# A change to a kernel

A Trainium2 kernel in raw Bass. Each change is traced through the code before it is run; then its result is given, and at the end why.

## The inputs

From the reference program:

~~~python
kernel_name = 'mk_xattn_seq_d2_seqx_r4_78b9ad'
~~~

The reference program's inputs, by name, type and shape:

~~~text
x: float32 [16, 128, 512]
ctx_2048: float32 [16, 128, 512]
L0_xattn_ln1_w: float32 [512]
L0_xattn_ln1_b: float32 [512]
L0_xattn_ln2_w: float32 [512]
L0_xattn_ln2_b: float32 [512]
L0_xattn_maa_x: float32 [512]
L0_xattn_maa_w1: float32 [512, 160]
L0_xattn_maa_w2: float32 [5, 32, 512]
L0_xattn_maa_stack: float32 [5, 512]
L0_xattn_time_decay: float32 [512]
L0_xattn_decay_w1: float32 [512, 64]
L0_xattn_decay_w2: float32 [64, 512]
L0_xattn_faaaa: float32 [32, 16]
L0_xattn_Wr: float32 [512, 512]
L0_xattn_Wk: float32 [512, 512]
L0_xattn_Wv: float32 [512, 512]
L0_xattn_Wg: float32 [512, 512]
L0_xattn_Wo: float32 [512, 512]
L0_xattn_gn_w: float32 [512]
L0_xattn_gn_b: float32 [512]
L0_xattn_ffn_maa_k: float32 [512]
L0_xattn_ffn_maa_r: float32 [512]
L0_xattn_ffn_Wk: float32 [512, 512]
L0_xattn_ffn_Wr: float32 [512, 512]
L0_xattn_ffn_Wv: float32 [512, 512]
L1_xattn_ln1_scale: float32 [512]
L1_xattn_ln1_offset: float32 [512]
L1_xattn_wq1: float32 [512, 2048]
L1_xattn_bq1: float32 [2048]
L1_xattn_wk1: float32 [512, 2048]
L1_xattn_bk1: float32 [2048]
L1_xattn_wv1: float32 [512, 2048]
L1_xattn_bv1: float32 [2048]
L1_xattn_wo1: float32 [2048, 512]
L1_xattn_bo1: float32 [512]
L1_xattn_bias_k1: float32 [1, 1, 16, 128]
L1_xattn_bias_v1: float32 [1, 1, 16, 128]
L1_xattn_ln2_scale: float32 [512]
L1_xattn_ln2_offset: float32 [512]
L1_xattn_wq2: float32 [512, 2048]
L1_xattn_bq2: float32 [2048]
L1_xattn_wk2: float32 [512, 2048]
L1_xattn_bk2: float32 [2048]
L1_xattn_wv2: float32 [512, 2048]
L1_xattn_bv2: float32 [2048]
L1_xattn_wo2: float32 [2048, 512]
L1_xattn_bo2: float32 [512]
L1_xattn_bias_k2: float32 [1, 1, 16, 128]
L1_xattn_bias_v2: float32 [1, 1, 16, 128]
L1_xattn_ln_mlp_scale: float32 [512]
L1_xattn_ln_mlp_offset: float32 [512]
L1_xattn_w_fc1: float32 [512, 2048]
L1_xattn_b_fc1: float32 [2048]
L1_xattn_w_fc2: float32 [2048, 512]
L1_xattn_b_fc2: float32 [512]
~~~

## The kernel

This version passes the check below. Parts that the changes do not touch are left out, as marked.

~~~python
import math
from contextlib import ExitStack
import numpy as np
import concourse.bass as bass
from concourse import mybir
ALU = mybir.AluOpType
ACT = mybir.ActivationFunctionType
AX = mybir.AxisListType.X
F32 = mybir.dt.float32
FR = mybir.dt.float32r
P = 128
B, L, E = 16, 128, 512
EC = E // P
NQ = B // 4
QT = 4 * L
# ... lines 16 to 20 left out
LORA = 32
# ... lines 22 to 24 left out
VEC = {n: i * EC for i, n in enumerate(VEC_NAMES)}
NV = len(VEC_NAMES) * EC
class Steps:
    def __init__(self, engine, sem, base=0):
        self.engine, self.sem, self.base, self.n = engine, sem, base, 0
# ... lines 30 to 45 left out
def layernorm_dve(v, x4, xn4, stats, mv, std, rstd, bn_done, stats_ready, std_ready, xn0_ready, n, link):
# ... lines 47 to 49 left out
    for b in range(4):
        v.tensor_scalar(xn4[:, b, :], x4[:, b, :], mv[:, b, 0:1], rstd[:, b:b + 1], ALU.subtract,
                        ALU.mult).then_inc(xn0_ready, 1)
def time_mix(nc, io, x2):
    J = 6
    MIX = [None, 1, 3, 0, 2, 4]
    STEPS = 32
    with ExitStack() as ctx:
# ... lines 58 to 66 left out
        def sem(n):
            return ctx.enter_context(nc.semaphore("tm_" + n))
        vec = sb("vec", [P, NV])
# ... lines 70 to 74 left out
        pick_k = sb("pick_k", [P, P + HS - 1])
        spread_v = sb("spread_v", [P, HS, P], FR)
        prev = sb("prev", [P, EC, B])
        eps = sb("eps", [P, 1])
        rest = sb("rest", [1, 1])
        w_hi = sb("w_hi", [P, 5, EC, E], FR)
        w_lo = sb("w_lo", [P, 5, EC, E], FR)
        lora1 = (sb("lora1_hi", [P, EC, 160], FR), sb("lora1_lo", [P, EC, 160], FR))
        dec1 = (sb("dec1_hi", [P, EC, 64], FR), sb("dec1_lo", [P, EC, 64], FR))
        lora2 = sb("lora2", [P, E])
        lora2p = sb("lora2p", [96, 4, E], FR)
        dec2 = sb("dec2", [64, E])
        xq, v_hi = shared("xq", [P, 4, E], "v_hi", [P, EC, QT])
        stats = sb("stats", [P, 4, 6])
        mv = sb("mv", [P, 4, 2])
        std = sb("std", [P, 4])
        rstd = sb("rstd", [P, 4])
        s0 = sb("s0", [P, EC, HS, 4])
        xn = sb("xn", [P, EC, 4, L + 1])
        sx = sb("sx", [P, EC, QT])
        xf = sb("xf", [P, EC, QT])
        x_hi = sb("x_hi", [P, EC, QT], FR)
        x_lo = sb("x_lo", [P, EC, QT], FR)
        h5 = sb("h5", [P, QT])
        ew = sb("ew", [P, QT])
        grs = sb("grs", [P, P])
        wd = sb("wd", [P, EC, 4, L])
        rr, h5_split = shared("rr", [P, EC, QT], "h5_split", [P, 4, QT])
        kk, kk_fr = shared("kk", [P, EC, 4, L + 1], "y_hi", [P, EC, 4, L + 1])
        vv_at = nc.sbuf_base
        vv, vv_fr = shared("vv", [P, EC, 4, L + 1], "y_lo", [P, EC, 4, L + 1])
        packed = nc.alloc_sbuf_tensor_at("tm_packed", [96, 4, QT], FR, offset=vv_at)
        gg, v_lo = shared("gg", [P, EC, QT], "v_lo", [P, EC, QT])
        pj = [ps("pj0", [P, QT]), ps("pj1", [P, QT])]
        mx = [ps("mx0", [P, QT]), ps("mx1", [P, QT])]
        vb = ps("vb", [P, 4, QT])
        first_in, const_in = sem("first_in"), sem("const_in")
        rr_in, gg_in, spread_in = sem("rr_in"), sem("gg_in"), sem("spread_in")
        w_hi_ready, w_ready = sem("w_hi_ready"), sem("w_ready")
        x_in = [sem("x_in%d" % b) for b in range(2)]
        quad_in, x2_out, res_added = sem("quad_in"), sem("x2_out"), sem("res_added")
        ready, pad_ready = sem("ready"), sem("pad_ready")
        ln_step, stats_ready, std_ready, xn0_ready = sem("ln_step"), sem("stats_ready"), sem("std_ready"), sem("xn0_ready")
        xnT_full, xn_ready, sx_ready = sem("xnT_full"), sem("xn_ready"), sem("sx_ready")
        xf_ready, hi_ready, split_ready, x_used = sem("xf_ready"), sem("hi_ready"), sem("split_ready"), sem("x_used")
# ... lines 120 to 126 stand in the diff
        rs_ready, rs_used, att_ready = sem("rs_ready"), sem("rs_used"), sem("att_ready")
        g_full, g_ready = sem("g_full"), sem("g_ready")
        cent_full, cent_out, var_full, gstd_ready = sem("cent_full"), sem("cent_out"), sem("var_full"), sem("gstd_ready")
        grstd_ready, unpacked = sem("grstd_ready"), sem("unpacked")
        y_ready, y_hi_ready, y_split_ready, wo_full = sem("y_ready"), sem("y_hi_ready"), sem("y_split_ready"), sem("wo_full")
        def flat(tile):
            return tile[:, :, :, :].rearrange("p a b c -> p (a b c)")[:, 0:4 * QT].rearrange("p (a b) -> p a b", a=4)
        def quad3(ap):
            return ap.rearrange("p (b t) -> p b t", b=4)
        state = [flat(xn)[:, 0:2, :], flat(xn)[:, 2:4, :]]
        prod = [xf[:, 0:2, :], xf[:, 2:4, :], sx[:, 0:2, :], sx[:, 2:4, :]]
        y_hi = kk_fr[:, :, :, 1:L + 1]
        y_lo = vv_fr[:, :, :, 1:L + 1]
        dh = h5[0:64, :]
        h4 = ew[0:LORA, :]
        xnT = [pj[0], pj[1], mx[0], mx[1]]
        raw_lora1 = sx[:, 0:2, :].rearrange("p a b -> p (a b)")[:, 0:640].rearrange("p (c m) -> p c m", c=EC)
        raw_dec1 = sx[:, 2, 0:256].rearrange("p (c m) -> p c m", c=EC)
        raw_spread = flat(kk).rearrange("p a b -> p (a b)")
        raw_lora2 = wd[:].rearrange("p c b t -> p c (b t)")[0:96, :, :]
        FIRST = (("vec", vec), ("ident", ident), ("prev1", prev))
        CONSTS = (("head_sum", head_sum), ("centre", centre), ("head_mean4", head_mean4), ("unpack", unpack), ("pick_k", pick_k), ("dec2", dec2))
        N_CONST = 16 * (len(CONSTS) + 1)
        block = ctx.enter_context(nc.Block())
        def x_used_wait(engine, q, j, c):
            if c < EC - 1:
                engine.wait_ge(x_used, q * 15 + (j * 3 + c + 1))
            elif j == 0:
                engine.wait_ge(lora_full, q * 3 + 2)
            elif j == 1:
                engine.wait_ge(lora_full, q * 3 + 3)
            else:
                engine.wait_ge(f_full, q * 12 + (j - 1) * 4)
        def quads(engine, quad):
            quad(0, True, False)
            with engine.Fori(1, NQ - 1) as q:
                quad(q, False, False)
            quad(NQ - 1, False, True)
        @block.sync
        def _(sp):
            def load_x(q, b):
                sp.dma_start(xq[:, b, :], io["x"][bass.ds(q * 4 + b, 1)].rearrange("a t e -> (a t) e")).then_inc(x_in[b // 3], 16)
            for b in range(4):
                load_x(0, b)
            for name, tile in FIRST:
                sp.dma_start(tile[:], io[name]).then_inc(first_in, 16)
            sp.dma_start(raw_lora1, io["lora1"]).then_inc(first_in, 16)
            sp.dma_start(raw_dec1, io["dec1"]).then_inc(first_in, 16)
            sp.dma_start(rr[:], io["l0w"][0]).then_inc(rr_in, 16)
            sp.dma_start(lora2[:], io["lora2"][0:P, :]).then_inc(const_in, 16)
            sp.dma_start(raw_lora2, io["lora2r"]).then_inc(spread_in, 16)
            sp.dma_start(gg[:], io["l0w"][1]).then_inc(gg_in, 16)
# ... lines 179 to 186 stand in the diff
                        sp.dma_start(gg[:], io["l0w"][j]).then_inc(gg_in, 16)
                if not last:
                    for b in range(4):
                        sp.wait_ge(vb_full, q * STEPS + 8 * (b + 1))
                        load_x(q + 1, b)
                sp.wait_ge(rs_used, q * STEPS + STEPS)
                sp.dma_start(rr[:], io["x"][bass.ds(q * 4, 4)].rearrange("b t e -> t b e")).then_inc(quad_in, 16)
                sp.wait_ge(res_added, q * 4 + 4)
                sp.dma_start(x2[bass.ds(q * 4, 4)].rearrange("b t e -> t b e"), rr[:]).then_inc(x2_out, 16)
            quads(sp, quad)
            sp.wait_ge(x2_out, NQ * 16 + 16)
        @block.gpsimd
# ... lines 199 to 209 stand in the diff
                    gp.tensor_tensor(x_lo[:, c, :], xf[:, c, :], x_hi[:, c, :], ALU.subtract).then_inc(split_ready, 1)
            lo(0, 0)
            gp.wait_ge(w_ready, 4)
            gp.memset(wd[:], 0.0).then_inc(ready, 1)
# ... lines 214 to 226 stand in the diff
                gp.memset(vv[:, :, :, 0:1], 0.0).then_inc(pad_ready, 1)
                gp.wait_ge(w_hi_ready, 6)
                gp.memset(kk[:, :, :, 0:1], 1.0).then_inc(pad_ready, 1)
                lo(q, J - 1)
                gp.wait_ge(split_ready, (q + 1) * (4 * J))
                for t in range(STEPS):
                    if t in (2, 3):
                        gp.wait_ge(bonus_full, q * 4 + (2 * t - 2))
                    if t >= 4:
                        gp.wait_ge(rs_used, q * STEPS + (t - 3))
                    gp.wait_ge(scanned, q * (3 * STEPS) + 3 * (t + 1))
                    g = t // 8
                    gp.tensor_tensor(prod[t % 4], state[t % 2], rr[:, g:g + 1, :].broadcast_to([P, 2, QT]), ALU.mult).then_inc(rs_ready, 1)
        @block.scalar
        def _(act):
            def split_w(j):
                if j == 0:
                    act.wait_ge(rr_in, 16)
                    raw = rr
                else:
                    act.wait_ge(gg_in, j * 16)
                    raw = gg
                act.activation(w_hi[:, j], raw[:], ACT.Copy).then_inc(w_hi_ready, 1)
            def roots(q):
                act.wait_ge(stats_ready, q + 1)
                act.activation(std[:, :], mv[:, :, 1], ACT.Sqrt, bias=eps[:]).then_inc(std_ready, 1)
            def quad(q, first, last):
                def hi(j, c):
                    act.wait_ge(xf_ready, q * (4 * J) + (4 * j + c + 1))
                    if j > 0:
                        x_used_wait(act, q, j - 1, c)
                    elif not first:
                        act.wait_ge(g_full, q * 4)
                    act.activation(x_hi[:, c, :], xf[:, c, :], ACT.Copy).then_inc(hi_ready, 1)
                def decay(f):
                    act.wait_ge(decay_full, q * 4 + (f + 1))
                    if first and f == 0:
                        act.wait_ge(ready, 2)
                    if f > 0:
                        act.wait_ge(decay_out, q * 8 + 2 * f)
                    else:
                        act.wait_ge(hl_lo, q * 2 + 2)
                    col = VEC["time_decay"] + f
                    act.activation(ew[:], pj[(1 + f) % 2][:], ACT.Exp, bias=vec[:, col:col + 1]).then_inc(decay_out, 1)
                    act.wait_ge(decay_out, q * 8 + (2 * f + 1))
                    act.activation(wd[:, f, :, 1:L], quad3(ew[:])[:, :, 0:L - 1], ACT.Exp, scale=-1.0).then_inc(decay_out, 1)
                def evacuate(j, f):
                    act.wait_ge(f_full, q * 12 + ((j - 2) * 4 + f + 1))
                    if j == 2:
                        if f == 0:
                            act.wait_ge(pack_in[0], q * 48 + 48)
                            act.wait_ge(pack_in[1], q * 144 + 144)
                        ins = act.activation(rr[:, f, :], vb[:, f, :], ACT.Copy)
                    elif j == 3:
                        ins = act.activation(kk[:, f, :, 1:L + 1], quad3(vb[:, f, :]), ACT.Copy)
                    else:
                        ins = act.activation(vv[:, f, :, 1:L + 1], quad3(vb[:, f, :]), ACT.Copy)
                    ins.then_inc(f_free, 1)
                def value_hi(c):
                    act.wait_ge(f_free, q * 12 + (8 + c + 1))
                    act.activation(quad3(v_hi[:, c, :]), vv[:, c, :, 0:L], ACT.Copy).then_inc(v_hi_ready, 1)
                def normalised(c):
                    act.wait_ge(xnT_full, q * 4 + (c + 1))
                    act.activation(xn[:, c, :, 1:L + 1], quad3(xnT[c][:]), ACT.Identity,
                                   bias=vec[:, VEC["ln1_b"] + c:VEC["ln1_b"] + c + 1],
                                   scale=vec[:, VEC["ln1_w"] + c:VEC["ln1_w"] + c + 1]).then_inc(xn_ready, 1)
                def gate(f):
                    act.wait_ge(g_full, q * 4 + (f + 1))
                    act.activation(gg[:, f, :], pj[1][:], ACT.Silu).then_inc(g_ready, 1)
                def square(f):
                    act.wait_ge(cent_full, q * 4 + (f + 1))
                    act.activation(ew[:], mx[f % 2][:], ACT.Square).then_inc(cent_out, 1)
                    w = VEC["gn_w"] + f
                    act.activation(vv[:, f, :, 1:L + 1], quad3(mx[f % 2][:]), ACT.Identity, scale=vec[:, w:w + 1]).then_inc(cent_out, 1)
                def deviation(f):
                    act.wait_ge(var_full, q * 4 + (f + 1))
                    act.activation(grs[:], pj[0][:, 0:P], ACT.Sqrt, bias=eps[:]).then_inc(gstd_ready, 1)
                def gated_hi(f):
                    act.wait_ge(y_ready, q * 8 + (2 * f + 2))
                    act.activation(y_hi[:, f], vv[:, f, :, 1:L + 1], ACT.Copy).then_inc(y_hi_ready, 1)
                normalised(0)
                normalised(1)
                hi(0, 0)
                normalised(2)
                hi(0, 1)
                normalised(3)
                hi(0, 2)
                hi(0, 3)
                act.wait_ge(lora_full, q * 3 + 1)
                act.activation(h5[:], pj[0][:], ACT.Tanh).then_inc(lora_out, 1)
                act.wait_ge(lora_full, q * 3 + 2)
                act.activation(h4, pj[1][0:LORA, :], ACT.Tanh).then_inc(lora_out, 1)
                act.wait_ge(lora_out, q * 3 + 1)
                act.wait_ge(x2_out, q * 16 + 16)
                act.activation(h5_split[:, 0, :], h5[:], ACT.Copy).then_inc(hl_hi, 1)
                act.wait_ge(lora_out, q * 3 + 2)
                act.activation(h5_split[0:LORA, 2, :], h4, ACT.Copy).then_inc(hl_hi, 1)
# ... lines 324 to 326 left out
                for c in range(EC):
                    hi(1, c)
# ... lines 329 to 332 left out
                for c in range(3):
                    hi(2, c)
                act.wait_ge(lora_full, q * 3 + 3)
                act.wait_ge(hl_lo, q * 2 + 1)
                act.activation(dh, pj[0][0:64, :], ACT.Tanh).then_inc(lora_out, 1)
                hi(2, 3)
                if first:
                    split_w(2)
                for j in range(2, 5):
                    for c in range(3):
                        hi(j + 1, c)
# ... lines 344 to 350 left out
                    hi(j + 1, 3)
# ... lines 352 to 381 left out
            act.wait_ge(ready, 1)
            roots(0)
            split_w(0)
            act.wait_ge(first_in, 16 * (len(FIRST) + 2))
            quads(act, quad)
        @block.vector
        def _(v):
            def split_w(j):
                v.wait_ge(w_hi_ready, (3, 5, 7, 8, 9)[j])
                v.tensor_tensor(w_lo[:, j], (gg if j else rr)[:], w_hi[:, j], ALU.subtract).then_inc(w_ready, 1)
            def norm_stats(q, b):
                if b == 0:
                    v.wait_ge(x_in[0], q * 48 + 48)
                elif b == 3:
                    v.wait_ge(x_in[1], q * 16 + 16)
                v.bn_stats(stats[:, b, :], xq[:, b, :]).then_inc(ln_step, 1)
            def norm_aggregate(q):
                v.wait_ge(ln_step, q * 5 + 4)
                v.memset(rstd[:, :], 1.0)
                for b in range(4):
                    ins = v.bn_aggr(mv[:, b, :], stats[:, b, :])
                ins.then_inc(stats_ready, 1)
            def norm_apply(q):
                v.wait_ge(std_ready, q + 1)
                v.reciprocal(rstd[:, :], std[:, :]).then_inc(ln_step, 1)
                v.wait_ge(ln_step, q * 5 + 5)
                for b in range(4):
                    v.tensor_scalar(xf[:, b, :], xq[:, b, :], mv[:, b, 0:1], rstd[:, b:b + 1], ALU.subtract,
                                    ALU.mult).then_inc(xn0_ready, 1)
            def quad(q, first, last):
                def value_lo(c):
                    v.wait_ge(v_hi_ready, q * 4 + (c + 1))
                    v.tensor_tensor(quad3(v_lo[:, c, :]), vv[:, c, :, 0:L], quad3(v_hi[:, c, :]), ALU.subtract).then_inc(v_split_ready, 1)
                def bonus(c):
                    v.wait_ge(bonus_full, q * 4 + (c + 1))
                    v.wait_ge(v_split_ready, q * 4 + (c + 1))
                    v.tensor_tensor(vv[:, c, :, 1:L + 1], quad3((pj[0], pj[1], mx[1], pj[0])[c][:]), vv[:, c, :, 1:L + 1],
                                    ALU.mult).then_inc(bonus_used, 1)
                def add_bonus(f):
                    v.wait_ge(rs_used, q * STEPS + 8 * (f + 1))
                    v.wait_ge(bonus_used, q * 4 + (f + 1))
                    v.tensor_tensor(vv[:, f, :, 1:L + 1], quad3(mx[f % 2][:]), vv[:, f, :, 1:L + 1], ALU.add).then_inc(att_ready, 1)
                def inverse(f):
                    v.wait_ge(gstd_ready, q * 4 + (f + 1))
                    v.reciprocal(grs[:], grs[:]).then_inc(grstd_ready, 1)
# ... lines 427 to 437 stand in the diff
                    v.tensor_tensor(y_lo[:, f], vv[:, f, :, 1:L + 1], y_hi[:, f], ALU.subtract).then_inc(y_split_ready, 1)
                v.tensor_copy(xn[:, :, :, 0], prev[:, :, bass.ds(q * 4, 4)]).then_inc(sx_ready, 1)
                v.wait_ge(sx_ready, q * 5 + 1)
                for c in range(EC):
                    v.wait_ge(xn_ready, q * 4 + (c + 1))
                    v.tensor_tensor(quad3(sx[:, c, :]), xn[:, c, :, 0:L], xn[:, c, :, 1:L + 1], ALU.subtract).then_inc(sx_ready, 1)
                    if c == 0:
                        v.wait_ge(xnT_full, q * 4 + 4)
                    m = VEC["maa_x"] + c
                    v.wait_ge(sx_ready, q * 5 + (c + 2))
                    v.scalar_tensor_tensor(out=quad3(xf[:, c, :]), in0=quad3(sx[:, c, :]), scalar=vec[:, m:m + 1],
                                           in1=xn[:, c, :, 1:L + 1], op0=ALU.mult, op1=ALU.add).then_inc(xf_ready, 1)
                v.wait_ge(hl_hi, q * 2 + 1)
                v.tensor_tensor(h5_split[:, 1, :], h5[:], h5_split[:, 0, :], ALU.subtract).then_inc(hl_lo, 1)
                v.wait_ge(hl_hi, q * 2 + 2)
                v.tensor_tensor(h5_split[0:LORA, 3, :], h4, h5_split[0:LORA, 2, :], ALU.subtract).then_inc(hl_lo, 1)
                if first:
                    v.wait_ge(w_hi_ready, 4)
                    v.tensor_tensor(lora2p[32:64], raw_lora2[32:64], lora2p[32:64], ALU.subtract).then_inc(w_ready, 1)
                for j in range(1, J):
                    for c in range(EC):
                        s = VEC["stack%d" % MIX[j]] + c
# ... lines 460 to 469 stand in the diff
                for c in range(EC):
                    u = VEC["faaaa"] + c
                    v.scalar_tensor_tensor(out=quad3(sx[:, c, :]), in0=quad3(rr[:, c, :]), scalar=vec[:, u:u + 1],
                                           in1=kk[:, c, :, 1:L + 1], op0=ALU.mult, op1=ALU.mult).then_inc(ruk_ready, 1)
                value_lo(0)
                v.wait_ge(pad_ready, q * 2 + 2)
                v.wait_ge(decay_out, q * 8 + 8)
                for t in range(STEPS):
                    g = t // 8
                    pair = vb[:, 2 * (t % 2):2 * (t % 2) + 2, :]
                    pair4 = pair.rearrange("p d (b t) -> p d b t", b=4)
                    v.wait_ge(s0_set, q * STEPS + (t + 1))
                    v.tensor_tensor(pair4, pair4, kk[:, g:g + 1, :, 0:L].broadcast_to([P, 2, 4, L]), ALU.mult).then_inc(scanned, 1)
                    if t >= 2:
                        v.wait_ge(rs_ready, q * STEPS + (t - 1))
                    v.wait_ge(scanned, q * (3 * STEPS) + (3 * t + 1))
                    for d in range(2):
                        v.tensor_tensor_scan(state[t % 2][:, d, :], wd[:, g].rearrange("p b t -> p (b t)"), pair[:, d, :], 0.0,
                                             ALU.mult, ALU.add).then_inc(scanned, 1)
                    if t == 0:
                        bonus(0)
                    if 1 <= t <= 3:
                        value_lo(t)
                    if t in (2, 3):
                        bonus(t - 1)
                    if t == 5:
                        bonus(3)
                    for f in range(3):
                        if t == 8 * f + 10:
                            add_bonus(f)
                        if t == 8 * f + 14:
                            inverse(f)
                        if t == 8 * f + 15:
                            gated(f)
                        if t == 8 * f + 17:
                            gated_lo(f)
                if not last:
                    for b in range(3):
                        norm_stats(q + 1, b)
                gated_lo(2)
                add_bonus(3)
                if not last:
                    norm_stats(q + 1, 3)
                    norm_aggregate(q + 1)
                inverse(3)
                gated(3)
                gated_lo(3)
                if not last:
                    norm_apply(q + 1)
                v.wait_ge(quad_in, q * 32 + 32)
                for b in range(4):
                    v.wait_ge(wo_full, q * 4 + (b + 1))
                    v.tensor_tensor(rr[:, b, :], rr[:, b, :], vb[:, b, :], ALU.add).then_inc(res_added, 1)
            v.memset(std[:], 1.0)
            for b in range(4):
                norm_stats(0, b)
            norm_aggregate(0)
            v.wait_ge(w_hi_ready, 2)
            v.tensor_tensor(lora1[1][:], raw_lora1, lora1[0][:], ALU.subtract).then_inc(w_ready, 1)
            v.tensor_tensor(dec1[1][:], raw_dec1, dec1[0][:], ALU.subtract).then_inc(w_ready, 1)
            norm_apply(0)
            split_w(0)
            v.wait_ge(first_in, 16 * (len(FIRST) + 2))
            v.wait_ge(w_ready, 3)
            quads(v, quad)
        @block.tensor
        def _(pe):
            def quad(q, first, last):
                def mix(j, c):
                    if j >= J:
# ... lines 540 to 546 stand in the diff
                        if c == 0 and j == 2:
                            pe.wait_ge(pack_in[0], q * 48 + 48)
                        elif c == 0:
                            pe.wait_ge(pack_in[1], q * 144 + 144)
                        lhs, rhs = lora2p[:, j - 2, c * P:(c + 1) * P], packed[:, j - 2, :]
                    pe.matmul(mx[n % 2][:], lhs, rhs, start=True, stop=True).then_inc(mx_full, 1)
                def stage(j, c):
                    start, last_c = c == 0, c == EC - 1
                    if first and start:
                        pe.wait_ge(w_ready, (2, 2, 3, 5, 6)[j])
                    pe.wait_ge(split_ready, q * (4 * J) + (4 * j + c + 1))
                    x = (x_hi[:, c, :], x_lo[:, c, :])
                    if j == 0:
                        for k, rows in ((0, P), (1, LORA)):
                            ins = mm3(pe, pj[k][0:rows, :], [t[:, c, k * P:k * P + rows] for t in lora1], x, start, last_c)
                            if last_c:
                                ins.then_inc(lora_full, 1)
                    elif j == 1:
                        if start:
                            pe.wait_ge(lora_out, q * 3 + 1)
                        ins = mm3(pe, pj[0][0:64, :], [t[:, c, :] for t in dec1], x, start, last_c)
                        if last_c:
                            ins.then_inc(lora_full, 1)
                    else:
                        for f in range(EC):
                            if start and j > 2:
                                pe.wait_ge(f_free, q * 12 + ((j - 3) * 4 + f + 1))
                            elif start and not first and f == 0:
                                pe.wait_ge(res_added, q * 4)
                            ins = mm3(pe, vb[:, f, :], [t[:, j - 2, c, f * P:(f + 1) * P] for t in (w_hi, w_lo)], x, start, last_c)
                            if last_c:
                                ins.then_inc(f_full, 1)
                    if not last_c:
                        ins.then_inc(x_used, 1)
                def decay(f):
                    if f == 0:
                        pe.wait_ge(lora_out, q * 3 + 3)
                    elif f > 1:
                        pe.wait_ge(decay_out, q * 8 + (2 * f - 3))
                    pe.matmul(pj[(1 + f) % 2][:], dec2[:, f * P:(f + 1) * P], dh, start=True, stop=True).then_inc(decay_full, 1)
                def bonus(c):
                    pe.wait_ge(ruk_ready, q * 4 + (c + 1))
                    if c == 3:
                        pe.wait_ge(bonus_used, q * 4 + 1)
                    pe.matmul((pj[0], pj[1], mx[1], pj[0])[c][:], head_sum[:], sx[:, c, :], start=True, stop=True).then_inc(bonus_full, 1)
                def spread(t):
                    if t >= STEPS:
                        return
                    g = t // 8
                    if t % 8 == 0:
                        pe.wait_ge(v_split_ready, q * 4 + (g + 1))
                    if t < 2:
                        pe.wait_ge(f_free, q * 12 + (8 + 2 * t + 2))
                    else:
                        pe.wait_ge(scanned, q * (3 * STEPS) + 3 * (t - 1))
                    for e in range(2):
                        d = 2 * (t % 8) + e
                        pe.matmul(vb[:, 2 * (t % 2) + e, :], spread_v[:, d, :], v_hi[:, g, :], start=True, stop=False)
                        ins = pe.matmul(vb[:, 2 * (t % 2) + e, :], spread_v[:, d, :], v_lo[:, g, :], start=False, stop=True)
                    ins.then_inc(vb_full, 1)
                def accumulate(t):
                    g = t // 8
                    if t == 8:
                        pe.wait_ge(bonus_used, q * 4 + 3)
                    elif t % 8 == 0 and g >= 2:
                        pe.wait_ge(cent_out, q * 8 + (2 * g - 2))
                    pe.wait_ge(rs_ready, q * STEPS + (t + 1))
                    for e in range(2):
                        d = 2 * (t % 8) + e
                        ins = pe.matmul(mx[g % 2][:], pick_k[:, HS - 1 - d:HS - 1 - d + P], prod[t % 4][:, e, :], start=d == 0, stop=d == 15)
                    ins.then_inc(rs_used, 1)
                def gate(f, half):
                    if half == 0:
                        if f == 0:
                            pe.wait_ge(bonus_used, q * 4 + 2)
                            pe.wait_ge(split_ready, q * (4 * J) + 4 * J)
                        else:
                            pe.wait_ge(g_ready, q * 4 + f)
                        if first and f == 0:
                            pe.wait_ge(w_ready, 7)
                    for c in (2 * half, 2 * half + 1):
                        ins = mm3(pe, pj[1][:], [t[:, 3, c, f * P:(f + 1) * P] for t in (w_hi, w_lo)], (x_hi[:, c, :], x_lo[:, c, :]),
                                  c == 0, c == EC - 1)
                    if half == 1:
                        ins.then_inc(g_full, 1)
                def centred(f):
                    pe.wait_ge(att_ready, q * 4 + (f + 1))
                    pe.matmul(mx[f % 2][:], centre[:], vv[:, f, :, 1:L + 1], start=True, stop=True).then_inc(cent_full, 1)
                def variance(f):
                    pe.wait_ge(cent_out, q * 8 + (2 * f + 1))
# ... lines 637 to 643 stand in the diff
                def unpacks(f):
                    pe.wait_ge(grstd_ready, q * 4 + (f + 1))
                    for b in range(4):
                        ins = pe.matmul(pj[0][:, b * L:(b + 1) * L], unpack[:, b, :], grs[:], start=True, stop=True)
                    ins.then_inc(unpacked, 1)
                def output(c):
                    pe.wait_ge(y_split_ready, q * 4 + (c + 1))
                    for b in range(4):
                        ins = mm3(pe, vb[:, b, :], (y_hi[:, c, b, :], y_lo[:, c, b, :]),
                                  (w_hi[:, 4, c, :], w_lo[:, 4, c, :]), c == 0, c == EC - 1)
                        if c == EC - 1:
                            ins.then_inc(wo_full, 1)
                for b in range(4):
                    pe.wait_ge(xn0_ready, q * 4 + (b + 1))
                    for c in range(EC):
                        ins = pe.transpose(xnT[c][:, b * P:(b + 1) * P], xf[:, b, c * P:(c + 1) * P], ident[:])
                        if b == 3:
                            ins.then_inc(xnT_full, 1)
                for c in range(EC):
                    if c == 0:
                        pe.wait_ge(xn_ready, q * 4 + 2)
                    stage(0, c)
                if first:
                    pe.wait_ge(const_in, N_CONST)
                pe.wait_ge(lora_out, q * 3 + 1)
                pe.wait_ge(xn_ready, q * 4 + 4)
                for c in range(EC):
                    mix(1, c)
                if first:
                    pe.wait_ge(w_ready, 4)
                for j in range(1, 5):
                    if j > 1:
                        mix(j + 1, 0)
                        mix(j + 1, 1)
                    stage(j, 0)
                    if j == 2:
                        decay(0)
                    if j > 1:
                        mix(j + 1, 2)
                    stage(j, 1)
                    if j == 2:
                        decay(1)
                    if j == 1:
                        mix(2, 0)
                        mix(2, 1)
# ... lines 689 to 732 left out
def channel_mix(nc, io, x2, x3):
    with ExitStack() as ctx:
# ... lines 735 to 738 left out
        def sem(n):
            return ctx.enter_context(nc.semaphore("cm_" + n))
        vec = sb("vec", [P, NV])
# ... lines 742 to 754 left out
        xn = sb("xn", [P, EC, 4, L + 1])
        sx = sb("sx", [P, EC, QT])
        xf = [sb("xk", [P, EC, QT]), sb("xr", [P, EC, QT])]
# ... lines 758 to 770 left out
        sx_ready, xf_ready, hi_ready, split_ready = sem("sx_ready"), sem("xf_ready"), sem("hi_ready"), sem("split_ready")
# ... lines 772 to 777 left out
        def _(sp):
            sp.dma_start(xq[:], x2[0:4].rearrange("b t e -> t b e")).then_inc(x_in, 16)
            for tile, name in ((vec, "vec"), (ident, "ident"), (prev, "prev0")):
# ... lines 781 to 796 left out
        def _(gp):
            gp.memset(eps[:], EPS).then_inc(ready, 1)
            gp.memset(rest[:], 0.0).then_inc(x3_out, 16)
        @block.scalar
        def _(act):
# ... lines 802 to 807 left out
            def normalised(q):
                act.wait_ge(xnT_full, q + 1)
                for c in range(EC):
                    act.activation(xn[:, c, :, 1:L + 1], tr[:, c, :].rearrange("p (b t) -> p b t", b=4), ACT.Identity,
                                   bias=vec[:, VEC["ln2_b"] + c:VEC["ln2_b"] + c + 1],
                                   scale=vec[:, VEC["ln2_w"] + c:VEC["ln2_w"] + c + 1]).then_inc(xn_ready, 1)
            def mix_hi(q, j):
                for c in range(EC):
                    act.wait_ge(xf_ready, q * 8 + (4 * j + c + 1))
                    act.activation(x_hi[j][:, c, :], xf[j][:, c, :], ACT.Copy).then_inc(hi_ready, 1)
            def square(q):
# ... lines 819 to 821 left out
                for c in range(EC):
                    act.wait_ge(k2_ready, q * 4 + (c + 1))
                    act.activation(k2_hi[:, c, :], xf[0][:, c, :], ACT.Copy).then_inc(k2_hi_ready, 1)
# ... lines 825 to 848 left out
        def _(v):
# ... lines 850 to 860 left out
            def shift(q):
                v.tensor_copy(xn[:, :, :, 0], prev[:, :, bass.ds(q * 4, 4)]).then_inc(prev_ready, 1)
                v.wait_ge(prev_ready, q + 1)
                for c in range(EC):
                    v.wait_ge(xn_ready, q * 4 + (c + 1))
                    v.tensor_tensor(sx[:, c, :].rearrange("p (b t) -> p b t", b=4), xn[:, c, :, 0:L],
                                    xn[:, c, :, 1:L + 1], ALU.subtract).then_inc(sx_ready, 1)
            def mix(q, j, name):
                for c in range(EC):
                    v.wait_ge(sx_ready, q * 4 + (c + 1))
                    m = VEC[name] + c
                    v.scalar_tensor_tensor(out=xf[j][:, c, :].rearrange("p (b t) -> p b t", b=4),
                                           in0=sx[:, c, :].rearrange("p (b t) -> p b t", b=4), scalar=vec[:, m:m + 1],
                                           in1=xn[:, c, :, 1:L + 1], op0=ALU.mult, op1=ALU.add).then_inc(xf_ready, 1)
                for c in range(EC):
                    v.wait_ge(hi_ready, q * 8 + (4 * j + c + 1))
                    v.tensor_tensor(x_lo[j][:, c, :], xf[j][:, c, :], x_hi[j][:, c, :], ALU.subtract).then_inc(split_ready, 1)
            def square(q):
                for c in range(EC):
                    v.wait_ge(relu_ready, q * 4 + (c + 1))
                    v.tensor_tensor(xf[0][:, c, :], relu[:, c, :], relu[:, c, :], ALU.mult).then_inc(k2_ready, 1)
                for c in range(EC):
                    v.wait_ge(k2_hi_ready, q * 4 + (c + 1))
                    v.tensor_tensor(k2_lo[:, c, :], xf[0][:, c, :], k2_hi[:, c, :], ALU.subtract).then_inc(k2_split_ready, 1)
            def add(q):
                v.wait_ge(res_in, q * 16 + 16)
                for b in range(4):
                    v.wait_ge(gate_ready, q * 4 + (b + 1))
                    v.wait_ge(y_full, q * 4 + (b + 1))
                    v.tensor_tensor(gy[:, b, :], gate[:, b, :], mm[:, b, :], ALU.mult).then_inc(gated, 1)
                    v.wait_ge(gated, q * 4 + (b + 1))
                    v.tensor_tensor(xres[:, b, :], xres[:, b, :], gy[:, b, :], ALU.add).then_inc(added, 1)
# ... lines 893 to 901 left out
            with v.Fori(0, NQ - 1) as q:
# ... lines 903 to 908 left out
                add(q)
                mix(q + 1, 1, "ffn_maa_r")
            square(NQ - 1)
            add(NQ - 1)
# ... lines 913 to 958 left out
def cross_attend(nc, io, x3, out):
# ... lines 960 to 966 left out
    with ExitStack() as ctx:
# ... lines 968 to 971 left out
        def sem(n):
            return ctx.enter_context(nc.semaphore("ca_" + n))
        vec = sb("vec", [P, NV])
# ... lines 975 to 998 left out
        mxs = [sb("mx%d" % i, [P, 4]) for i in range(2)]
# ... lines 1000 to 1004 left out
        ps = ctx.enter_context(nc.psum_tensor("ca_ps", [P, 8, QT], F32))
# ... lines 1006 to 1068 left out
        def _(sp):
# ... lines 1070 to 1081 left out
            for tile, name in ((vec, "vec"), (ident, "ident"), (hv, "head_vec")):
# ... lines 1083 to 1127 left out
        def _(gp):
            gp.memset(eps[:], EPS).then_inc(ready, 1)
            def value_bias(i):
                gp.wait_ge(dv_in, 16 * (i + 1))
                if i > 0:
                    gp.wait_ge(v_out, i * 4)
                gp.tensor_tensor(dv[:], bvr[:, 0, :], bvr[:, 1, :], ALU.subtract).then_inc(dv_ready, 1)
            def add_bo(h, st, quad):
                gp.wait_ge(xn0_ready, ((h * 3 + st) * 2 + quad) * 4 + 4)
                for b in range(quad * 4, quad * 4 + 4):
                    ins = gp.tensor_tensor(xres[h][:, b, :], xres[h][:, b, :], bo[:, st, :], ALU.add)
                ins.then_inc(bo_added, 1)
            value_bias(0)
            gp.wait_ge(bo_in, 16)
# ... lines 1142 to 1153 left out
        def _(act):
# ... lines 1155 to 1186 left out
            def norm_hi(ln, st, quad):
                act.wait_ge(lnT_full, ln + 1)
                for c in (2, 3):
                    w, b_ = VEC["s%d" % (st + 1)] + c, VEC["o%d" % (st + 1)] + c
                    act.activation(lt[:, c, :], ps[:, LN_BANKS[c], :], ACT.Identity, bias=vec[:, b_:b_ + 1],
                                   scale=vec[:, w:w + 1]).then_inc(lh_act, 1)
# ... lines 1193 to 1325 left out
        def _(v):
# ... lines 1327 to 1338 left out
            def key_col(C, hd):
                v.wait_ge(k_full, C.n * 2 + (hd + 1))
                col = (C.st * 5 + HV["bias_k"]) * NH + hd
                v.tensor_scalar(kT[hd][:, :, L:KW], hv[:, bass.ds(C.g * 2 + col, 1)].rearrange("p (a b) -> p a b", b=1).broadcast_to([P, 4, 1]),
                                1.0, None, ALU.mult).then_inc(kcol, 1)
            def row_max(A, hd):
# ... lines 1345 to 1348 left out
                v.tensor_scalar(nbs[hd][:], mxs[hd][:], -SCALE, None, ALU.mult).then_inc(max_done, 1)
            def normalise(A, hd):
# ... lines 1351 to 1353 left out
                v.tensor_tensor(pr[hd][:, :, 0:L], pr[hd][:, :, 0:L],
                                rss[hd][:].rearrange("p (a b) -> p a b", b=1).broadcast_to([P, 4, L]), ALU.mult).then_inc(norm_done, 1)
            def context_lo(A, hd):
                v.wait_ge(ct_hi, A.n * 2 + (hd + 1))
                v.scalar_tensor_tensor(out=cT[hd][1][:], in0=ps[:, BANK_PV, :], scalar=head_col(A, "bias_v", hd),
                                       in1=cT[hd][0][:], op0=ALU.add, op1=ALU.subtract).then_inc(ct_split, 1)
            def add_output(U, b):
                v.wait_ge(bo_added, U.ln + 1)
                v.wait_ge(o_full, U.o * 4 + (b + 1))
                v.tensor_tensor(xres[U.h][:, U.quad * 4 + b, :], xres[U.h][:, U.quad * 4 + b, :], ps[:, BANK_O + b % 2, :],
                                ALU.add).then_inc(o_out, 1)
            def norm_stats(ln, h, quad):
                layernorm_stats(v, xres[h][:, quad * 4:quad * 4 + 4, :], stats, mv, rstd, bn_done, stats_ready, ln)
            def norm_apply(ln, h, quad):
# ... lines 1368 to 1372 left out
                for b in range(4):
                    v.tensor_scalar(lt[:, b, :], xres[h][:, quad * 4 + b, :], mv[:, b, 0:1], rstd[:, b:b + 1], ALU.subtract,
                                    ALU.mult).then_inc(xn0_ready, 1)
            def norm_lo(ln, st, quad, U):
                v.wait_ge(lnT_full, ln + 1)
                for c in (0, 1):
                    w, b_ = VEC["s%d" % (st + 1)] + c, VEC["o%d" % (st + 1)] + c
                    v.tensor_scalar(lt[:, c, :], ps[:, LN_BANKS[c], :], vec[:, w:w + 1], vec[:, b_:b_ + 1], ALU.mult, ALU.add).then_inc(lh_dve, 1)
# ... lines 1381 to 1717 left out
def layouts(i):
# ... lines 1719 to 1725 left out
    a["vec"] = vec_table(np.stack(vecs))
# ... lines 1727 to 1775 left out
~~~

## The check

Each version is built for the chip and then run in the instruction-level simulator with its race detector on. The run must end, and the outputs must be finite and agree with the reference within bounds. A version can fail by a data race, a semaphore race, a deadlock, NaN or inf, wrong values, a read of memory that it has not written, or a refusal by the build. The simulator fills memory that was never written with NaN and refuses most reads of bytes that still belong to an earlier tile.

## Change 1, to the kernel above

~~~diff
--- before.py
+++ after.py
@@ -120,7 +120,7 @@
         lora_full, lora_out, hl_hi, hl_lo = sem("lora_full"), sem("lora_out"), sem("hl_hi"), sem("hl_lo")
         pack_in = [sem("pack_in%d" % s) for s in range(2)]
         decay_full, decay_out = sem("decay_full"), sem("decay_out")
-        mx_full, mx_free, f_full, f_free = sem("mx_full"), sem("mx_free"), sem("f_full"), sem("f_free")
+        mx_full, mx_scaled, f_full, f_free = sem("mx_full"), sem("mx_scaled"), sem("f_full"), sem("f_free")
         v_hi_ready, v_split_ready = sem("v_hi_ready"), sem("v_split_ready")
         ruk_ready, bonus_full, bonus_used = sem("ruk_ready"), sem("bonus_full"), sem("bonus_used")
         vb_full, s0_set, scanned = sem("vb_full"), sem("s0_set"), sem("scanned")
@@ -179,8 +179,19 @@
             for name, tile in CONSTS:
                 sp.dma_start(tile[:], io[name]).then_inc(const_in, 16)
             sp.dma_start(raw_spread, io["spread_v"]).then_inc(spread_in, 16)
+            def pack(s, m):
+                hi, lo = (rr[32 * m:32 * m + 32, 0, :], rr[32 * m:32 * m + 32, 1, :]) if m < 4 else (rr[0:LORA, 2, :], rr[0:LORA, 3, :])
+                for k, part in enumerate((hi, hi, lo)):
+                    sp.dma_start(flat(vv)[32 * k:32 * k + 32, s, :], part).then_inc(pack_in[min(s, 1)], 16)
             def quad(q, first, last):
                 sp.dma_start(s0[:], io["s0"][bass.ds(q, 1)].rearrange("a p c d b -> (a p) c d b")).then_inc(quad_in, 16)
+                sp.wait_ge(hl_hi, q * 2 + 1)
+                sp.wait_ge(hl_lo, q * 2 + 1)
+                for s in range(3):
+                    pack(s, MIX[s + 2])
+                sp.wait_ge(hl_hi, q * 2 + 2)
+                sp.wait_ge(hl_lo, q * 2 + 2)
+                pack(3, MIX[5])
                 if first:
                     for j in range(2, 5):
                         sp.wait_ge(w_ready, 3 + j)
@@ -199,11 +210,6 @@
         def _(gp):
             gp.memset(eps[:], EPS).then_inc(ready, 1)
             gp.memset(rest[:], 0.0).then_inc(x2_out, 16)
-            def pack(s, m):
-                hi, lo = (h5_split[32 * m:32 * m + 32, 0, :], h5_split[32 * m:32 * m + 32, 1, :]) if m < 4 else (
-                    h5_split[0:LORA, 2, :], h5_split[0:LORA, 3, :])
-                for k, part in enumerate((hi, hi, lo)):
-                    gp.dma_start(packed[32 * k:32 * k + 32, s, :], part).then_inc(pack_in[min(s, 1)], 16)
             def lo(q, j):
                 for c in range(EC):
                     gp.wait_ge(hi_ready, q * (4 * J) + (4 * j + c + 1))
@@ -214,13 +220,6 @@
             for q in range(NQ):
                 if q > 0:
                     lo(q, 0)
-                gp.wait_ge(hl_hi, q * 2 + 1)
-                gp.wait_ge(hl_lo, q * 2 + 1)
-                for s in range(3):
-                    pack(s, MIX[s + 2])
-                gp.wait_ge(hl_hi, q * 2 + 2)
-                gp.wait_ge(hl_lo, q * 2 + 2)
-                pack(3, MIX[5])
                 for j in range(1, J - 1):
                     lo(q, j)
                 gp.wait_ge(mx_full, q * 20 + 20)
@@ -427,11 +426,11 @@
                 def gated(f):
                     v.wait_ge(unpacked, q * 4 + (f + 1))
                     v.wait_ge(cent_out, q * 8 + (2 * f + 2))
-                    v.tensor_tensor(vv[:, f, :, 1:L + 1], vv[:, f, :, 1:L + 1], quad3(pj[0][:]), ALU.mult).then_inc(y_ready, 1)
+                    v.tensor_tensor(quad3(pj[0][:]), vv[:, f, :, 1:L + 1], quad3(pj[0][:]), ALU.mult).then_inc(y_ready, 1)
                     b_ = VEC["gn_b"] + f
                     v.wait_ge(g_ready, q * 4 + (f + 1))
                     v.wait_ge(y_ready, q * 8 + (2 * f + 1))
-                    v.scalar_tensor_tensor(out=vv[:, f, :, 1:L + 1], in0=vv[:, f, :, 1:L + 1], scalar=vec[:, b_:b_ + 1],
+                    v.scalar_tensor_tensor(out=vv[:, f, :, 1:L + 1], in0=quad3(pj[0][:]), scalar=vec[:, b_:b_ + 1],
                                            in1=quad3(gg[:, f, :]), op0=ALU.add, op1=ALU.mult).then_inc(y_ready, 1)
                 def gated_lo(f):
                     v.wait_ge(y_hi_ready, q * 4 + (f + 1))
@@ -460,10 +459,10 @@
                         n = (j - 1) * 4 + c
                         v.wait_ge(split_ready, q * (4 * J) + (4 * (j - 1) + c + 1))
                         v.wait_ge(mx_full, q * 20 + (n + 1))
-                        v.scalar_tensor_tensor(out=xf[:, c, :], in0=mx[n % 2][:], scalar=vec[:, s:s + 1],
-                                               in1=sx[:, c, :], op0=ALU.add, op1=ALU.mult).then_inc(mx_free, 1)
-                        v.wait_ge(mx_free, q * 20 + (n + 1))
-                        v.tensor_tensor(quad3(xf[:, c, :]), quad3(xf[:, c, :]), xn[:, c, :, 1:L + 1], ALU.add).then_inc(xf_ready, 1)
+                        v.scalar_tensor_tensor(out=mx[n % 2][:], in0=mx[n % 2][:], scalar=vec[:, s:s + 1],
+                                               in1=sx[:, c, :], op0=ALU.add, op1=ALU.mult).then_inc(mx_scaled, 1)
+                        v.wait_ge(mx_scaled, q * 20 + (n + 1))
+                        v.tensor_tensor(quad3(xf[:, c, :]), quad3(mx[n % 2][:]), xn[:, c, :, 1:L + 1], ALU.add).then_inc(xf_ready, 1)
                     if first and j < J - 1:
                         split_w(j)
                 v.wait_ge(f_free, q * 12 + 8)
@@ -540,7 +539,7 @@
                         return
                     n = (j - 1) * 4 + c
                     if n >= 2:
-                        pe.wait_ge(mx_free, q * 20 + (n - 1))
+                        pe.wait_ge(xf_ready, q * (4 * J) + (4 + n - 1))
                     if j == 1:
                         lhs, rhs = lora2[32:64, c * P:(c + 1) * P], h5[32:64, :]
                     else:
@@ -637,7 +636,7 @@
                     if f == 0:
                         pe.wait_ge(bonus_used, q * 4 + 4)
                     else:
-                        pe.wait_ge(y_ready, q * 8 + (2 * f - 1))
+                        pe.wait_ge(y_ready, q * 8 + 2 * f)
                     for b in range(4):
                         ins = pe.matmul(pj[0][32 * b:32 * b + 32, 0:P], head_mean4[:], ew[:, b * L:(b + 1) * L], start=True, stop=True)
                     ins.then_inc(var_full, 1)
~~~

### Trace

1. Hunks in order.
- Line 120: semaphore `mx_free` becomes `mx_scaled`.
- Line 179: `pack` moves to the SP queue. Source is `rr`, destination is `flat(vv)`. Waits on `hl_hi` and `hl_lo`; increments `pack_in`.
- Lines 199 and 214: the GpSimd `pack` and its four waits go.
- Line 427: `gated` writes its product into `pj[0]` (PSUM) and reads it back.
- Line 460: the mix scale is written in place in `mx[n % 2]`; the add reads `mx`.
- Line 540: PE waits on `xf_ready` in place of `mx_free`.
- Line 637: `variance` waits for `y_ready` at `2 * f`, one count later.

2. Legality of the moved DMA. Before, `h5_split` was the source and `packed` (declared `FR`) the destination, on GpSimd. The Trainium skill, "DMA: Bandwidth & Descriptors", states that a float32r destination always casts and that casting is for the GpSimd queue only. The change uses `rr` and `vv`, the first names of their `shared` pairs. `shared` is left out. `vv` pairs with `vv_fr`, and `rr` is already the destination of `sp.dma_start(rr[:], io["x"]...)`, so both are the plain names. Plain to plain needs no cast on SP.

3. Shapes. `flat(vv)`: 4·4·129 = 2064 elements, first 2048 kept, viewed as [128, 4, 512]. Slice `[32k:32k+32, s, :]` is [32, 512] at element s·512, partitions 0 to 95. `packed` is [96, 4, 512] at `offset=vv_at`, the same bytes. `rr` is [128, 4, 512], like `h5_split`. MIX[2..4] = 3, 0, 2 gives source partitions 96, 0, 64; MIX[5] = 4 takes `rr[0:32, 2]` and `rr[0:32, 3]`. These match the removed indices.

4. Who writes the source bytes? `act.activation(h5_split[:, 0, :], ...)` increments `hl_hi`; `v.tensor_tensor(h5_split[:, 1, :], ...)` increments `hl_lo`. SP waits for both at q·2+1, and at q·2+2 for slots 2 and 3. The name `rr` itself was written whole by `sp.dma_start(rr[:], io["l0w"][0])` at the start and by `evacuate(2, f)` and the residual load in each quad. The same aliasing reads `rr` over bytes last written as `h5_split`; no tile framework is involved, and the bytes are written either way.

5. Who writes `packed` before its first read? The only writer under that name was `gp.dma_start(packed[...], part)`, now removed. The reader stays: `rhs = packed[:, j - 2, :]` in `mix`, with `lhs = lora2p`, both `FR`. First read: q = 0, `mix(2, 0)`, after `pack_in[0] >= 48`. The bytes at `vv_at` are then written by three DMAs, but under the name `vv`. `packed` was placed by its own `alloc_sbuf_tensor_at` call, a third tensor over the range. Under its own name it has no writer anywhere in the printed code after the change. Two consequences follow as questions. First: a float32r matmul operand now comes from a DMA into a plain fp32 name, with no rounding producer. Every other `FR` operand in the kernel is produced under an `FR` name (`x_hi`, `w_hi`, `y_hi` through `kk_fr`, `spread_v` staged through `raw_spread`), and that staging costs instructions which exist only to give such a producer. The values themselves came from `h5_split`, already rounded there, so numbers agree. Second: the simulator refuses most reads of bytes that belong to another tile; the last writer of these bytes is `vv`, the reader is `packed`. Against this, the passing code has `v.tensor_tensor(..., in0=vv ...)` and `y_lo` sharing bytes, but each of those reads follows a write under the reading name: `y_lo` is written by `gated_lo` before `output` reads it, `vv` by `evacuate` before `value_hi`. The read of `packed` has no such write. The source read in step 4 has the same shape: `rr` read after `h5_split` wrote. Step 4 closed too quickly; the first DMA at q = 0 reads `rr[96:128, 0, :]`, last written as `h5_split`. Both stand open as ownership faults.

6. Write-after-read on the destination. At q ≥ 1 the bytes were read by `output` as `y_lo`. ACT waits `x2_out >= q·16+16` before writing `h5_split`; that store followed `res_added`, which followed `wo_full`. SP packs after `hl_hi`, so the chain covers it. At q = 0, `raw_spread` sits in `kk`, not `vv`.

7. SP order and deadlock. At q = 0 SP now blocks on `hl_hi >= 2` before the `gg` loads at `w_ready` 5, 6, 7. `hl_hi` needs `lora_full` 1, 2 and `x2_out >= 16` (GpSimd memset), none dependent on those loads. At q ≥ 1 the previous quad's store is issued before the waits, giving `x2_out` = q·16+16. Counts: `pack_in[0]` 48 per quad; `pack_in[1]` 9·16 = 144. Both are waited only at the full count. The GpSimd pad `memset(vv[..., 0:1])` lost the `hl` waits but keeps `mx_full >= q·20+20`, which follows both pack waits on PE. No cycle forms.

8. In-place mix. One PSUM tensor input per instruction, fp32 writes: legal per the Trainium skill, "PSUM — Partial Sum Buffer". The add waits `mx_scaled`. `xf_ready` per quad: 4 from j = 0, then count 4+n+1 after add n. PE at n waits 4+n−1, the add of n−2, same bank. n = 2 gives 5 (add 0); n = 19 gives 22 (add 17). Later users of `mx[1]` (`bonus(2)`) wait `ruk_ready`, incremented by DVE after add 19; `mx[0]` in `accumulate(0)` waits `rs_ready`, later still. `xf` is now written by the add alone, still behind `split_ready`. This hunk holds.

9. `gated`. `pj[0]` is now read until the second op, count 2f+2. `variance(f+1)` waits 2(f+1): exact. After `gated(3)`, the next quad's transposes into `xnT[0]` wait `xn0_ready`, incremented by `norm_apply` after `gated_lo(3)`, which waited `y_hi_ready`, itself behind `y_ready` = 8. `bonus(3)` into `pj[0]` precedes `variance(0)` through `bonus_used >= 4`. The later wait needs `g_ready` f; `gate(f)` placement on PE is in lines left out.

10. Weighing. Hunks 5 to 7 close on their waits, and the SP ordering closes. What remains comes from the renaming: `packed`, an `FR` matmul operand, has lost its only writer and is filled through the fp32 name `vv`. A builder check on float32r producers would be met first, before any run; whether it follows the name `packed` across a manual placement, the Trainium skill does not say. In the run, reads of bytes last written under another name (`rr` at the first pack DMA, `packed` at `mix(2, 0)`) occur on every schedule. The bytes are written and correct, so a pass remains possible if only addresses count. The forecast is a refused read of `packed` or `rr`.

Verdict before the run: it reads memory that it has not written, or goes out of bounds (chance of passing: 35 in 100).

### Result

The version read memory that it had not written, or went out of bounds.

~~~text
RuntimeError: Attempt to read data for sbuf tensor tm_rr (id: 42) accessed memory that's potentially conflicting with
  - tm_h5_split_50 (line 64, 
~~~

## Why change 1 failed

Another version passed the same check. Against the failing version:

~~~diff
--- before.py
+++ after.py
@@ -179,19 +179,8 @@
             for name, tile in CONSTS:
                 sp.dma_start(tile[:], io[name]).then_inc(const_in, 16)
             sp.dma_start(raw_spread, io["spread_v"]).then_inc(spread_in, 16)
-            def pack(s, m):
-                hi, lo = (rr[32 * m:32 * m + 32, 0, :], rr[32 * m:32 * m + 32, 1, :]) if m < 4 else (rr[0:LORA, 2, :], rr[0:LORA, 3, :])
-                for k, part in enumerate((hi, hi, lo)):
-                    sp.dma_start(flat(vv)[32 * k:32 * k + 32, s, :], part).then_inc(pack_in[min(s, 1)], 16)
             def quad(q, first, last):
                 sp.dma_start(s0[:], io["s0"][bass.ds(q, 1)].rearrange("a p c d b -> (a p) c d b")).then_inc(quad_in, 16)
-                sp.wait_ge(hl_hi, q * 2 + 1)
-                sp.wait_ge(hl_lo, q * 2 + 1)
-                for s in range(3):
-                    pack(s, MIX[s + 2])
-                sp.wait_ge(hl_hi, q * 2 + 2)
-                sp.wait_ge(hl_lo, q * 2 + 2)
-                pack(3, MIX[5])
                 if first:
                     for j in range(2, 5):
                         sp.wait_ge(w_ready, 3 + j)
@@ -210,6 +199,11 @@
         def _(gp):
             gp.memset(eps[:], EPS).then_inc(ready, 1)
             gp.memset(rest[:], 0.0).then_inc(x2_out, 16)
+            def pack(s, m):
+                hi, lo = (h5_split[32 * m:32 * m + 32, 0, :], h5_split[32 * m:32 * m + 32, 1, :]) if m < 4 else (
+                    h5_split[0:LORA, 2, :], h5_split[0:LORA, 3, :])
+                for k, part in enumerate((hi, hi, lo)):
+                    gp.dma_start(packed[32 * k:32 * k + 32, s, :], part).then_inc(pack_in[min(s, 1)], 16)
             def lo(q, j):
                 for c in range(EC):
                     gp.wait_ge(hi_ready, q * (4 * J) + (4 * j + c + 1))
@@ -220,6 +214,13 @@
             for q in range(NQ):
                 if q > 0:
                     lo(q, 0)
+                gp.wait_ge(hl_hi, q * 2 + 1)
+                gp.wait_ge(hl_lo, q * 2 + 1)
+                for s in range(3):
+                    pack(s, MIX[s + 2])
+                gp.wait_ge(hl_hi, q * 2 + 2)
+                gp.wait_ge(hl_lo, q * 2 + 2)
+                pack(3, MIX[5])
                 for j in range(1, J - 1):
                     lo(q, j)
                 gp.wait_ge(mx_full, q * 20 + 20)
~~~

The message names the pair: a read under `tm_rr` of bytes owned by `tm_h5_split`. `shared("rr", ..., "h5_split", ...)` puts both names on one range. In quad 0, `act.activation(h5_split[:, 0, :], h5[:], ACT.Copy)` and `v.tensor_tensor(h5_split[:, 1, :], ...)` write it. SP then passes `hl_hi` and `hl_lo` at 1 and calls `pack(0, MIX[2])`, with m = 3. Its first DMA reads `rr[96:128, 0, :]`, last written as `h5_split`. The message gives no instruction, so this DMA is the likely reader.

The rule comes from the message and the check: most reads must use the name that last wrote the bytes. In the passing kernel, each printed read of `rr` follows a write as `rr`: the `l0w` load, `evacuate`, or the residual load.

The repair removes the SP `pack` and restores `gp.dma_start(packed[...], part)` with `h5_split` sources. Reader and writer names then agree on both sides, which cures the naming fault. GpSimd is required for the DMA as restored, whose destination `packed` is float32r: the Trainium skill, "DMA: Bandwidth & Descriptors", says a float32r destination always casts, and only GpSimd casts.

By the code, the bytes are written and ordered by `hl_hi` and `hl_lo`, so on this read only the checker objects; no run on the chip is shown.

The trace in hindsight. Step 5 decided it, naming the first DMA's read of `rr[96:128, 0, :]` after `h5_split` writes. Step 4's close, "the bytes are written either way", missed ownership; step 5 withdrew it. Step 5's "Every other `FR` operand ... is produced under an `FR` name" is not proved by the printed code: `y_hi` is written by ACT through `kk_fr`, but no printed line writes `spread_v`, whose producer is left out. Step 2 rested on the left-out `shared`. The result settles that names count, not addresses, and that the build accepted the writerless `packed`. The second suspected fault, `packed` read after writes as `vv`, was not reached; the passing version lacks it.

To carry over. When a DMA moves to another queue and its operands switch to an alias over the same SBUF bytes to avoid a cast, check that each read uses the name that last wrote those bytes, at the source and at the later reader of the destination.
